# A change to a kernel

A Trainium2 kernel in raw Bass. Each change is traced through the code before it is run; then its result is given, and at the end why.

## The inputs

From the reference program:

~~~python
kernel_name = 'mk_adaln_attn_ffn_d1_seqx_r8_ec3b6a'
~~~

The reference program's inputs, by name, type and shape:

~~~text
x: float32 [8, 128, 256]
cond_2048: float32 [8, 256]
L0_cond_coupling: float32 [256, 256]
L0_cond_bias: float32 [256]
L0_attn_qkv: float32 [256, 768]
L0_attn_o_proj: float32 [256, 256]
L0_attn_gamma: float32 [256]
L0_attn_beta: float32 [256]
L0_cond2_Wq: float32 [16, 128, 8]
L0_cond2_Wk: float32 [16, 128, 8]
L0_cond2_Wv: float32 [16, 128, 8]
L0_cond2_Wo: float32 [128, 128]
L0_ffn_w_gate_up: float32 [2048, 256]
L0_ffn_w_down: float32 [256, 1024]
~~~

## The kernel

This version passes the check below. Parts that the changes do not touch are left out, as marked.

~~~python
from contextlib import ExitStack
import concourse.bass as bass
from concourse import mybir
P = 128
B, T, N = 8, 128, 256
NC = N // P
COLS = NC * B
TOK = B * T
HALF = 512
INTER = 1024
NJ = INTER // P
HEADS, DK = 16, 8
DT = 0.01
EPS_P = 0.08
ALPHA, BETA, CLAMP = 0.7, 0.8, 20.0
P_SHIFT = ALPHA / BETA
E2 = 0.5 * DT * EPS_P
LN_EPS = 1e-5
NEG = -1e30
UNROLL = 8
GATE_UP_COLS = NC * 2 * INTER
W_COLS = GATE_UP_COLS + NJ * N
SPLIT_STEPS = 96
SPLIT_COLS = W_COLS // SPLIT_STEPS
MASKED = -3e38
STEP = [0.5 * DT, 0.5 * DT, DT, DT / 6.0]
LINEAR = [0.5 * DT, 0.5 * DT, DT, 1.0 / 3.0 + DT / 6.0]
CUBIC = [0.5 * DT / 3.0, 0.5 * DT / 3.0, DT / 3.0, DT / 18.0]
ALU = mybir.AluOpType
ACT = mybir.ActivationFunctionType
F32 = mybir.dt.float32
F16 = mybir.dt.float16
F32R = mybir.dt.float32r
U32 = mybir.dt.uint32
AX_X = mybir.AxisListType.X
EXPONENT = 0x7F800000
def fhn_attention_ffn(nc, x_feat, x_tok, cond_feat, cond_row, coupling_t, bias, wq_t, wk_t, wv_t,
                      wo, gamma, beta, wq2_t, wk2_t, wv2_t, wo2, w_gate_up_t, w_down_t, out):
    with ExitStack() as ctx:
        def sb(name, shape, dt=F32):
            return ctx.enter_context(nc.sbuf_tensor(name, shape, dt))
        def sem(name):
            return ctx.enter_context(nc.semaphore(name))
        psum = ctx.enter_context(nc.psum_tensor("psum", [P, 8, HALF], F32))
# ... lines 45 to 69 left out
        cclip = sb("cclip", [1, 1])
        cpow = sb("cpow", [1, 2])
        cscale = sb("cscale", [P, 2])
        cscaled = sb("cscaled", [P, NC, N])
        c_hi = sb("c_hi", [P, NC, N], F16)
        c_lo = sb("c_lo", [P, NC, N], F16)
        gain = sb("gain", [P, 4])
        bias_d = sb("bias_d", [P, NC])
        drive = sb("drive", [P, T + 1, COLS])
        q = sb("q", [P, 4, COLS])
        qc = sb("qc", [P, COLS])
        p1 = sb("p1", [P, COLS])
        pu = sb("pu", [P, COLS])
        ps_ = sb("ps_", [P, COLS])
        p2 = sb("p2", [P, COLS])
        p3 = sb("p3", [P, COLS])
        p4 = sb("p4", [P, COLS])
        y = sb("y", [P, 4, COLS])
        g = sb("g", [P, 4, COLS])
        bq = sb("bq", [P, COLS])
        gp = sb("gp", [P, COLS])
        w = sb("w", [P, 4, COLS])
        drive_now = sb("drive_now", [P, COLS])
        r3 = sb("r3", [P, COLS])
        v1 = sb("v1", [P, COLS])
        v2 = sb("v2", [P, COLS])
        v3 = sb("v3", [P, COLS])
        s1 = sb("s1", [P, COLS])
        s2 = sb("s2", [P, COLS])
        u = sb("u", [P, 4, COLS])
        base = sb("base", [P, 4, COLS])
        th = psum[:, 2, 0:COLS]
        th_hi = sb("th_hi", [P, COLS], F16)
        th_lo = sb("th_lo", [P, COLS], F16)
        trace = sb("trace", [P, T, COLS])
        xn = drive[:, 0:T, :].rearrange("p t c -> p (t c)").rearrange("p (b n) -> p b n", b=B)
        z = trace[:, :, :].rearrange("p t c -> p (t c)").rearrange("p (c n) -> p c n", c=NC)
        wqk = sb("wqk", [P, NC, N])
        wvo = sb("wvo", [P, NC, N])
        resid = sb("resid", [P, B, N])
        stats = sb("stats", [P, B, 6])
        mv = sb("mv", [P, B, 2])
        vare = sb("vare", [P, B])
        std = sb("std", [P, B])
        rstd = sb("rstd", [P, B])
# ... lines 115 to 156 left out
        zeroed = sem("zeroed")
        consts = sem("consts")
        cmax_done = sem("cmax_done")
        ones_done = sem("ones_done")
        cmax_row = sem("cmax_row")
        cpow_all = sem("cpow_all")
        cprep = sem("cprep")
        c_split = sem("c_split")
        bias_done = sem("bias_done")
        drive_done = sem("drive_done")
        gain_done = sem("gain_done")
        q_ready = [sem(f"q_ready{s}") for s in range(4)]
        clip_ready = sem("clip_ready")
        pu_ready = sem("pu_ready")
        hi_ready = [sem(f"hi_ready{s}") for s in range(4)]
        tanh_ready = [sem(f"tanh_ready{s}") for s in range(4)]
        lo_ready = [sem(f"lo_ready{s}") for s in range(4)]
        coupled = [sem(f"coupled{s}") for s in range(4)]
        w_ready = [sem(f"w_ready{s}") for s in range(4)]
        u_ready = [sem(f"u_ready{s}") for s in range(4)]
        base_ready = [sem(f"base_ready{s}") for s in range(4)]
        p_ready = [sem(f"p_ready{s}") for s in range(4)]
        gp_ready = sem("gp_ready")
        bq_ready = sem("bq_ready")
        drive_fed = sem("drive_fed")
        saved = sem("saved")
        w_hi_done = sem("w_hi_done")
        w_split = sem("w_split")
        folded = sem("folded")
        folded_out = sem("folded_out")
        km_done = sem("km_done")
        tq_ready = sem("tq_ready")
        tq_copied = sem("tq_copied")
        resid_done = sem("resid_done")
        stats_done = sem("stats_done")
        mv_done = sem("mv_done")
# ... lines 193 to 242 left out
        @block.sync
        def _(sp):
            sp.dma_start(ct[:, :, :], coupling_t).then_inc(ct_in, 16)
            sp.dma_start(cf[:, :], cond_feat).then_inc(cond_in, 16)
            sp.dma_start(bias_sb[:, :], bias).then_inc(bias_in, 16)
            sp.dma_start(xf[:, :, :], x_feat).then_inc(xf_in, 16)
            for dst, src in ((wqt, wq_t), (wkt, wk_t), (wvt, wv_t), (wo_sb, wo)):
                sp.dma_start(dst[:, :, :], src).then_inc(attn_in, 16)
            for dst, src in ((gam, gamma), (bet, beta)):
                sp.dma_start(dst[:, :], src).then_inc(attn_in, 16)
            sp.dma_start(wq2[:, :], wq2_t).then_inc(w2_in, 16)
            sp.dma_start(wk2[:, :], wk2_t).then_inc(w2_in, 16)
# ... lines 255 to 265 left out
            sp.wait_ge(out_done, 16 * B)
        @block.gpsimd
        def _(pool):
            nc.gpsimd.memset(ident[:, :], 0.0).then_inc(zeroed, 1)
            nc.gpsimd.memset(causal[:, :], 0.0).then_inc(zeroed, 1)
            nc.gpsimd.memset(ones_row[:, :], 1.0).then_inc(ones_done, 1)
            pool.wait_ge(zeroed, 2)
            nc.gpsimd.affine_select(out=ident[:, :], in_=ident[:, :], compare_op=ALU.not_equal, fill=1.0,
                                    base=0, pattern=[[-1, P]], channel_multiplier=1).then_inc(consts, 1)
            nc.gpsimd.affine_select(out=causal[:, :], in_=causal[:, :], compare_op=ALU.is_ge, fill=MASKED,
                                    base=0, pattern=[[-1, T]], channel_multiplier=1).then_inc(consts, 1)
            pool.sem_inc(saved, 1)
            nc.gpsimd.memset(drive[:, T, :], 0.0).then_inc(drive_done, 1)
            pool.wait_ge(drive_done, 3)
            nc.gpsimd.tensor_copy(drive_now[:, :], drive[:, 0, :]).then_inc(drive_fed, 1)
            def step(t):
                pool.wait_ge(bq_ready, t + 1)
                nc.gpsimd.tensor_copy(drive_now[:, :], drive[:, bass.ds(t + 1, 1), :].rearrange("p a c -> p (a c)"))\
                    .then_inc(drive_fed, 1)
                pool.wait_ge(clip_ready, t + 2)
                nc.gpsimd.tensor_copy(trace[:, bass.ds(t, 1), :].rearrange("p a c -> p (a c)"),
                                      qc[:, :]).then_inc(saved, 1)
            with pool.Fori(0, T - SPLIT_STEPS) as t:
                step(t)
            pool.wait_ge(ffn_in, 32)
            with pool.Fori(T - SPLIT_STEPS, T) as t:
                step(t)
                piece = bass.ds((t - (T - SPLIT_STEPS)) * SPLIT_COLS, SPLIT_COLS)
                nc.gpsimd.tensor_copy(w_hi[:, piece], w_ffn[:, piece]).then_inc(w_hi_done, 1)
                pool.wait_ge(w_hi_done, t - (T - SPLIT_STEPS) + 1)
                nc.gpsimd.tensor_tensor(w_lo[:, piece], w_ffn[:, piece], w_hi[:, piece].bitcast(F32),
                                        ALU.subtract).then_inc(w_split, 1)
            pool.wait_ge(hm_in, 16)
            nc.gpsimd.tensor_scalar(km[:, :, :], hm[:, :, :], -1.0, 1.0, ALU.mult, ALU.add).then_inc(km_done, 1)
            pool.wait_ge(km_done, 1)
            nc.gpsimd.tensor_scalar(km[:, :, :], km[:, :, :], NEG, 1.0, ALU.mult, ALU.mult).then_inc(km_done, 1)
            pool.wait_ge(xt_in, 16)
            for i in range(4):
                pool.wait_ge(tq_copied, i + 1)
                nc.gpsimd.tensor_tensor(resid[:, 2 * i:2 * i + 2, :], xt[:, 2 * i:2 * i + 2, :],
                                        qtok[:, 2 * i:2 * i + 2, :], ALU.add).then_inc(resid_done, 1)
        @block.scalar
        def _(act):
            act.wait_ge(xf_in, 16)
            act.wait_ge(bias_done, 2)
            for c in range(NC):
                nc.scalar.activation(drive[:, 0:T, c * B:(c + 1) * B], xf[:, :, c * B:(c + 1) * B],
                                     ACT.Identity, bias=bias_d[:, c:c + 1],
                                     scale=0.5 * DT).then_inc(drive_done, 1)
            with act.Fori(0, T, UNROLL) as t0:
                count = [act.snap(t0 + k) for k in range(1, UNROLL + 1)]
                for now in count:
                    for s in range(4):
                        act.wait_ge(q_ready[s], now)
                        nc.scalar.activation(th_hi[:, :], q[:, s, :], ACT.Tanh).then_inc(hi_ready[s], 1)
                        nc.scalar.activation(th, q[:, s, :], ACT.Tanh).then_inc(tanh_ready[s], 1)
            for i in range(4):
                act.wait_ge(tq_ready, i + 1)
                nc.scalar.activation(qtok[:, 2 * i:2 * i + 2, :].rearrange("p a n -> p (a n)"),
                                     psum[:, i, :], ACT.Copy).then_inc(tq_copied, 1)
            act.wait_ge(folded, 1)
            nc.scalar.activation(wqk[:, :, :].rearrange("p c n -> p (c n)"), psum[:, 4, :], ACT.Copy).then_inc(folded_out, 1)
            nc.scalar.activation(wvo[:, :, :].rearrange("p c n -> p (c n)"), psum[:, 5, :], ACT.Copy).then_inc(folded_out, 1)
            nc.scalar.activation(a2[:, :], psum[:, 6, 0:P], ACT.Copy, scale=DK ** -0.5)
            nc.scalar.activation(wvo2[:, :], psum[:, 6, P:2 * P], ACT.Copy).then_inc(folded_out, 1)
            act.wait_ge(var_done, 1)
            nc.scalar.activation(std[:, :], vare[:, :], ACT.Sqrt).then_inc(std_done, 1)
            act.wait_ge(w_split, SPLIT_STEPS)
            act.wait_ge(attn_in, 16 * 6)
            for i in range(2):
                act.wait_ge(xnt_psum, i + 1)
                nc.scalar.activation(xnt[:, 1, i * HALF:(i + 1) * HALF], psum[:, 6 + i, :], ACT.Identity,
                                     bias=bet[:, 1:2], scale=gam[:, 1:2]).then_inc(xnt_act, 1)
            for i in range(2):
                act.wait_ge(z_psum, 2 * i + 2)
                nc.scalar.activation(z[:, 1, i * HALF:(i + 1) * HALF], psum[:, 2 + i, :],
                                     ACT.Copy).then_inc(z_act, 1)
            for i in range(2):
                act.wait_ge(vo_psum, 2 * i + 2)
                nc.scalar.activation(vo[:, 4 * i + 2:4 * i + 4, :].rearrange("p a n -> p (a n)"),
                                     psum[:, 5 + 2 * i, :], ACT.Copy).then_inc(vo_act, 1)
            for b in range(B):
                act.wait_ge(nmax_done, b // 4 + 1)
                nc.scalar.activation(ex[:, b, :], sm[:, b, :], ACT.Exp, bias=nmax[:, b:b + 1],
                                     accum_out=rsum[:, b:b + 1]).then_inc(ex_done, 1)
            act.wait_ge(ext_psum, 2)
            nc.scalar.activation(ext[:, 4:8, :].rearrange("p a n -> p (a n)"), psum[:, 3, :],
                                 ACT.Copy).then_inc(ext_act, 1)
            for i in range(4):
                act.wait_ge(z2_psum, i + 1)
                nc.scalar.activation(z2[:, 2 * i:2 * i + 2, :].rearrange("p a n -> p (a n)"),
                                     psum[:, i, :], ACT.Copy).then_inc(z2_act, 1)
            for i in range(4):
                act.wait_ge(vo2_psum, i + 1)
                nc.scalar.activation(vo2[:, 2 * i:2 * i + 2, :, :].rearrange("p a c n -> p (a c n)"),
                                     psum[:, 4 + i, :], ACT.Copy).then_inc(vo2_act, 1)
            for b in range(B):
                act.wait_ge(nmax2_done, b + 1)
                if b >= 2:
                    act.wait_ge(ext2_psum, b - 1)
                for c in range(NC):
                    nc.scalar.activation(ex2[:, b % 2, c, :], sm2[:, b % 2, c, :], ACT.Exp,
                                         bias=nmax2[:, b, c:c + 1],
                                         accum_out=sum2[:, b, c:c + 1]).then_inc(ex2_done, 1)
            for n in range(2 * NJ):
                act.wait_ge(gu_psum, n + 1)
                if n >= 2:
                    act.wait_ge(hid_done, 2 * n - 2)
                nc.scalar.activation(sg[:, n % 2, :], psum[:, 4 + 2 * (n % 2), :], ACT.Silu).then_inc(silu_done, 1)
        @block.vector
        def _(dve):
            stt = nc.vector.scalar_tensor_tensor
            dve.wait_ge(ct_in, 16)
            nc.vector.reduce_max(cmax[:, :], ct[:, :, :].rearrange("p c n -> p (c n)"), AX_X,
                                 apply_absolute_value=True).then_inc(cmax_done, 1)
            dve.wait_ge(bias_in, 16)
            nc.vector.tensor_scalar(bias_d[:, :], bias_sb[:, :], -P_SHIFT, 0.5 * DT, ALU.add,
                                    ALU.mult).then_inc(bias_done, 2)
            dve.wait_ge(cmax_row, 1)
            nc.vector.reduce_max(call[:, :], psum[0:1, 3, 0:P], AX_X).then_inc(cprep, 1)
# ... lines 386 to 395 left out
            nc.vector.tensor_scalar(cscaled[:, :, :], ct[:, :, :], cscale[:, 1:2], 2.0 ** 12, ALU.mult,
                                    ALU.mult).then_inc(cprep, 1)
            for s in range(4):
                nc.vector.tensor_scalar(gain[:, s:s + 1], cscale[:, 0:1], STEP[s] * 2.0 ** -13, None,
                                        ALU.mult).then_inc(gain_done, 1)
            dve.wait_ge(cprep, 6)
            nc.vector.tensor_copy(c_hi[:, :, :], cscaled[:, :, :]).then_inc(cprep, 1)
            dve.wait_ge(cprep, 7)
            nc.vector.tensor_tensor(c_lo[:, :, :], cscaled[:, :, :], c_hi[:, :, :],
                                    ALU.subtract).then_inc(c_split, 1)
            dve.wait_ge(cond_in, 16)
            nc.vector.tensor_scalar(p1[:, :], cf[:, :], -P_SHIFT, None, ALU.add).then_inc(p_ready[0], 1)
            nc.vector.tensor_copy(qc[:, :], cf[:, :]).then_inc(clip_ready, 1)
            dve.sem_inc(pu_ready, 1)
            nc.vector.tensor_copy(q[:, 0, :], cf[:, :]).then_inc(q_ready[0], 1)
            dve.wait_ge(gain_done, 4)
            dve.wait_ge(drive_fed, 1)
            def axpy(dst, a, scalar, b, op1=ALU.add):
                return stt(out=dst, in0=a, scalar=scalar, in1=b, op0=ALU.mult, op1=op1)
            def square(s, qs):
                return stt(out=w[:, s, :], in0=qs, scalar=CUBIC[s], in1=qs, op0=ALU.mult,
                           op1=ALU.mult).then_inc(w_ready[s], 1)
            def cubic(s, qs, now):
                dve.wait_ge(w_ready[s], now)
                stt(out=u[:, s, :], in0=w[:, s, :], scalar=LINEAR[s], in1=qs, op0=ALU.subtract,
                    op1=ALU.mult).then_inc(u_ready[s], 1)
            def split_tanh(s, now):
                dve.wait_ge(tanh_ready[s], now)
                nc.vector.tensor_tensor(th_lo[:, :], th, th_hi[:, :], ALU.subtract).then_inc(lo_ready[s], 1)
            def sum_base(s, now):
                dve.wait_ge(u_ready[s], now)
                axpy(base[:, s, :], g[:, s, :], 1.0 / 3.0 if s == 3 else 1.0, u[:, s, :],
                     ALU.subtract).then_inc(base_ready[s], 1)
            def add_coupling(s, now):
                dve.wait_ge(coupled[s], now)
                stt(out=q[:, (s + 1) % 4, :].rearrange("p (c b) -> p c b", c=NC), in0=psum[:, 0:NC, 0:B],
                    scalar=gain[:, s:s + 1], in1=base[:, s, :].rearrange("p (c b) -> p c b", c=NC),
                    op0=ALU.mult, op1=ALU.add).then_inc(q_ready[(s + 1) % 4], 1)
            def stage_one_inputs(now):
                dve.wait_ge(p_ready[0], now)
                axpy(gp[:, :], p1[:, :], -0.5 * DT, drive_now[:, :]).then_inc(gp_ready, 1)
                dve.wait_ge(clip_ready, now)
                square(0, qc[:, :])
                dve.wait_ge(gp_ready, now)
                nc.vector.tensor_tensor(g[:, 0, :], gp[:, :], qc[:, :], ALU.add)
            with dve.Fori(0, T, UNROLL) as t0:
                count = [dve.snap(t0 + k) for k in range(1, UNROLL + 2)]
                for now, after in zip(count, count[1:]):
                    stage_one_inputs(now)
                    split_tanh(0, now)
                    cubic(0, qc[:, :], now)
                    axpy(y[:, 0, :], p1[:, :], -BETA, qc[:, :])
                    sum_base(0, now)
                    dve.wait_ge(base_ready[0], now)
                    nc.vector.tensor_tensor(bq[:, :], qc[:, :], drive_now[:, :], ALU.add).then_inc(bq_ready, 1)
                    add_coupling(0, now)
                    axpy(p2[:, :], y[:, 0, :], E2, p1[:, :])
                    dve.wait_ge(q_ready[1], now)
                    square(1, q[:, 1, :])
                    axpy(g[:, 1, :], y[:, 0, :], -0.5 * DT * E2, g[:, 0, :])
                    axpy(v1[:, :], qc[:, :], -2.0, bq[:, :])
                    cubic(1, q[:, 1, :], now)
                    split_tanh(1, now)
                    axpy(y[:, 1, :], p2[:, :], -BETA, q[:, 1, :])
                    sum_base(1, now)
                    axpy(r3[:, :], bq[:, :], 2.0, qc[:, :], ALU.subtract)
                    dve.wait_ge(base_ready[1], now)
                    nc.vector.tensor_tensor(v2[:, :], v1[:, :], q[:, 1, :], ALU.add)
                    add_coupling(1, now)
                    axpy(p3[:, :], y[:, 1, :], E2, p1[:, :]).then_inc(p_ready[2], 1)
                    dve.wait_ge(q_ready[2], now)
                    square(2, q[:, 2, :])
                    axpy(s1[:, :], y[:, 1, :], 2.0, y[:, 0, :])
                    dve.wait_ge(p_ready[2], now)
                    axpy(g[:, 2, :], p3[:, :], -DT, r3[:, :])
                    cubic(2, q[:, 2, :], now)
                    split_tanh(2, now)
                    dve.wait_ge(drive_fed, after)
                    axpy(y[:, 2, :], p3[:, :], -BETA, q[:, 2, :])
                    sum_base(2, now)
                    dve.wait_ge(base_ready[2], now)
                    axpy(v3[:, :], q[:, 2, :], 2.0, v2[:, :])
                    add_coupling(2, now)
                    axpy(s2[:, :], y[:, 2, :], 2.0, s1[:, :])
                    axpy(p4[:, :], y[:, 2, :], 2.0 * E2, p1[:, :]).then_inc(p_ready[3], 1)
                    dve.wait_ge(q_ready[3], now)
                    square(3, q[:, 3, :])
                    dve.wait_ge(p_ready[3], now)
                    axpy(g[:, 3, :], p4[:, :], -0.5 * DT, v3[:, :])
                    cubic(3, q[:, 3, :], now)
                    split_tanh(3, now)
                    axpy(ps_[:, :], s2[:, :], DT * EPS_P / 6.0, p1[:, :])
                    dve.wait_ge(saved, now)
                    axpy(y[:, 3, :], p4[:, :], -BETA, q[:, 3, :])
                    sum_base(3, now)
                    dve.wait_ge(base_ready[3], now)
                    axpy(pu[:, :], y[:, 3, :], DT * EPS_P / 6.0, ps_[:, :]).then_inc(pu_ready, 1)
                    add_coupling(3, now)
                    dve.wait_ge(pu_ready, after)
                    nc.vector.tensor_scalar(p1[:, :], pu[:, :], -CLAMP - P_SHIFT, CLAMP - P_SHIFT, ALU.max,
                                            ALU.min).then_inc(p_ready[0], 1)
                    dve.wait_ge(q_ready[0], after)
                    nc.vector.tensor_scalar(qc[:, :], q[:, 0, :], -CLAMP, CLAMP, ALU.max,
                                            ALU.min).then_inc(clip_ready, 1)
            for b in range(B):
                dve.wait_ge(tq_copied, b // 2 + 1)
                nc.vector.bn_stats(stats[:, b, :], qtok[:, b, :]).then_inc(stats_done, 1)
            for b in range(B):
                dve.wait_ge(stats_done, b + 1)
                nc.vector.bn_aggr(mv[:, b, :], stats[:, b, :]).then_inc(mv_done, 1)
            dve.wait_ge(mv_done, B)
            nc.vector.tensor_scalar(vare[:, :], mv[:, :, 1], LN_EPS, None, ALU.add).then_inc(var_done, 1)
            dve.wait_ge(std_done, 1)
            nc.vector.reciprocal(rstd[:, :], std[:, :]).then_inc(rstd_done, 1)
            dve.wait_ge(rstd_done, 1)
            for b in range(B):
                nc.vector.tensor_scalar(xn[:, b, :], qtok[:, b, :], mv[:, b, 0:1], rstd[:, b:b + 1],
                                        ALU.subtract, ALU.mult).then_inc(xn_done, 1)
            dve.wait_ge(w_split, SPLIT_STEPS)
            dve.wait_ge(attn_in, 16 * 6)
            for i in range(2):
                dve.wait_ge(xnt_psum, i + 1)
                nc.vector.tensor_scalar(xnt[:, 0, i * HALF:(i + 1) * HALF], psum[:, 4 + i, :], gam[:, 0:1],
                                        bet[:, 0:1], ALU.mult, ALU.add).then_inc(xnt_dve, 1)
            for i in range(2):
                dve.wait_ge(z_psum, 2 * i + 1)
# ... lines 522 to 527 left out
            for i in range(2):
                dve.wait_ge(s_psum, i + 1)
                stt(out=sm[:, 4 * i:4 * i + 4, :], in0=psum[:, i, :].rearrange("p (a n) -> p a n", a=4),
                    scalar=float(N) ** -0.5, in1=causal[:, None, :].to_broadcast([P, 4, T]), op0=ALU.mult,
                    op1=ALU.add).then_inc(sm_done, 1)
                dve.wait_ge(sm_done, i + 1)
                nc.vector.tensor_reduce(nmax[:, 4 * i:4 * i + 4], sm[:, 4 * i:4 * i + 4, :], AX_X, ALU.max,
                                        negate=True).then_inc(nmax_done, 1)
            dve.wait_ge(ex_done, B)
            nc.vector.reciprocal(rinv[:, :], rsum[:, :]).then_inc(rinv_done, 1)
# ... lines 538 to 541 left out
            for b in range(B):
                dve.wait_ge(o_psum, b // 2 + 1)
                stt(out=x1[:, b, :], in0=psum[:, 4 + b // 2, (b % 2) * N:(b % 2 + 1) * N], scalar=rinv[:, b:b + 1],
                    in1=resid[:, b, :], op0=ALU.mult, op1=ALU.add).then_inc(x1_done, 1)
            dve.wait_ge(hm_in, 16)
            for b in range(B):
                dve.wait_ge(x1_done, b + 1)
                nc.vector.tensor_tensor(x1h[:, b, :], x1[:, b, :], hm[:, b, :], ALU.mult).then_inc(x1h_done, 1)
            dve.wait_ge(km_done, 2)
            def masked_max(b):
                dve.wait_ge(s2_psum, b + 1)
                if b >= 2:
                    dve.wait_ge(ex2_done, 2 * (b - 1))
                for c in range(NC):
                    nc.vector.tensor_tensor_reduce(out=sm2[:, b % 2, c, :], in0=psum[:, b % 2, c * N:(c + 1) * N],
                                                   in1=km[:, b, :], scale=1.0, scalar=MASKED, op0=ALU.add,
                                                   op1=ALU.max, accum_out=max2[:, b, c:c + 1]).then_inc(sm2_done, 1)
                dve.wait_ge(sm2_done, 2 * (b + 1))
                nc.vector.tensor_scalar(nmax2[:, b, :], max2[:, b, :], -1.0, None, ALU.mult).then_inc(nmax2_done, 1)
            def turned(b):
                dve.wait_ge(ext2_psum, b + 1)
                nc.vector.tensor_copy(ext2[:, b % 2, :, :].rearrange("p c n -> p (c n)"),
                                      psum[:, 2, :]).then_inc(ext2_done, 1)
                nc.vector.reciprocal(inv2[:, b, :], sum2[:, b, :]).then_inc(inv2_done, 1)
                dve.wait_ge(inv2_done, b + 1)
                nc.vector.tensor_tensor(r2[:, b, :], inv2[:, b, :],
                                        cf[:, :].rearrange("p (c b) -> p b c", c=NC)[:, b, :],
                                        ALU.mult).then_inc(r2_done, 1)
            def weighed(b):
                dve.wait_ge(h_psum, b + 1)
                dve.wait_ge(r2_done, b + 1)
                nc.vector.tensor_tensor(ht_hi[:, :, b * P:(b + 1) * P],
                                        psum[:, 3, 0:2 * P].rearrange("p (c e) -> p c e", c=NC),
                                        r2[:, b, :, None].to_broadcast([P, NC, P]), ALU.mult).then_inc(ht_hi_done, 1)
                dve.wait_ge(ht_hi_done, b + 1)
                for c in range(NC):
                    last = stt(out=ht_lo[:, c, b * P:(b + 1) * P], in0=psum[:, 3, c * P:(c + 1) * P],
                               scalar=r2[:, b, c:c + 1], in1=ht_hi[:, c, b * P:(b + 1) * P].bitcast(F32),
                               op0=ALU.mult, op1=ALU.subtract)
                last.then_inc(h_done, 1)
            def gated(n):
                dve.wait_ge(silu_done, n + 1)
                if n == NJ + 2:
                    dve.wait_ge(y_psum, B // 2)
                elif n >= 3:
                    dve.wait_ge(down_done, n - 2 if n < NJ + 2 else n - 3)
                nc.vector.tensor_tensor(hid_hi[:, n % 3, :], sg[:, n % 2, :],
                                        psum[:, 5 + 2 * (n % 2), :], ALU.mult).then_inc(hid_done, 1)
                nc.vector.tensor_tensor(hid[:, n % 2, :], sg[:, n % 2, :],
                                        psum[:, 5 + 2 * (n % 2), :], ALU.mult).then_inc(hid_done, 1)
                dve.wait_ge(hid_done, 2 * n + 2)
                nc.vector.tensor_tensor(hid_lo[:, n % 3, :], hid[:, n % 2, :], hid_hi[:, n % 3, :].bitcast(F32),
                                        ALU.subtract).then_inc(hid_split, 1)
            def finish(b):
                dve.wait_ge(y_psum, b + 1)
                nc.vector.tensor_tensor(yout[:, b, :], psum[:, b % 4, 0:N],
                                        x1[:, b, :], ALU.add).then_inc(y_done, 1)
            masked_max(0)
            masked_max(1)
# ... lines 601 to 610 left out
            for b in range(B // 2, B):
                finish(b)
        @block.tensor
        def _(pe):
            mm = nc.tensor.matmul
            pe.wait_ge(consts, 1)
            pe.wait_ge(cmax_done, 1)
            nc.tensor.transpose(psum[0:1, 3, 0:P], cmax[:, :], ident[:, :]).then_inc(cmax_row, 1)
            pe.wait_ge(ones_done, 1)
            pe.wait_ge(cprep, 4)
            mm(psum[:, 4, 0:2], ones_row[:, :], cpow[:, :], start=True, stop=True).then_inc(cpow_all, 1)
            pe.wait_ge(c_split, 1)
            def couple(m, part, th_part, start, stop):
                for k in range(NC):
                    last = mm(psum[:, m, 0:B], part[:, k, m * P:(m + 1) * P], th_part[:, k * B:(k + 1) * B],
                              start=(start and k == 0), stop=(stop and k == NC - 1))
                return last
            with pe.Fori(0, T, UNROLL) as t0:
                count = [pe.snap(t0 + k) for k in range(1, UNROLL + 1)]
                for now in count:
                    for s in range(4):
                        pe.wait_ge(hi_ready[s], now)
                        for m in range(NC):
                            couple(m, c_hi, th_hi, True, False)
                            couple(m, c_lo, th_hi, False, False)
                        pe.wait_ge(lo_ready[s], now)
                        for m in range(NC):
                            last = couple(m, c_hi, th_lo, False, True)
                        last.then_inc(coupled[s], 1)
            pe.wait_ge(consts, 1)
            pe.wait_ge(saved, T + 1)
            pe.wait_ge(q_ready[0], T + 1)
            for b in range(B):
                for c in range(NC):
                    last = nc.tensor.transpose(psum[:, b // 2, (b % 2) * N + c * P:(b % 2) * N + (c + 1) * P],
                                               trace[:, :, c * B + b], ident[:, :])
                if b % 2:
                    last.then_inc(tq_ready, 1)
            pe.wait_ge(attn_in, 16 * 6)
            for i, (left, right) in enumerate(((wqt, wkt), (wvt, wo_sb))):
                for m in range(NC):
                    for k in range(NC):
                        last = mm(psum[:, 4 + i, m * N:(m + 1) * N], left[:, k, m * P:(m + 1) * P], right[:, k, :],
                                  start=(k == 0), stop=(k == NC - 1))
            pe.wait_ge(w2_in, 16 * (3 + HEADS))
            mm(psum[:, 6, 0:P], wq2[:, :], wk2[:, :], start=True, stop=True)
            mm(psum[:, 6, P:2 * P], wv2[:, :], wo2_sb[:, :], start=True, stop=True).then_inc(folded, 1)
            pe.wait_ge(folded_out, 3)
            for b in range(B):
# ... lines 660 to 703 left out
            for i in range(4):
                pe.wait_ge(x1_done, 2 * i + 2)
                mm(psum[:, i, :], a2[:, :], x1[:, 2 * i:2 * i + 2, :].rearrange("p a n -> p (a n)"),
                   start=True, stop=True).then_inc(z2_psum, 1)
            pe.wait_ge(x1_done, B)
            for b in range(B):
# ... lines 710 to 712 left out
                if b % 2:
                    last.then_inc(vo2_psum, 1)
            def scores2(b):
                if b == 0:
                    pe.wait_ge(z2_act, 4)
                else:
                    pe.wait_ge(sm2_done, max(2 * (b - 1), 0))
                pe.wait_ge(x1h_done, b + 1)
                for c in range(NC):
                    last = mm(psum[:, b % 2, c * N:(c + 1) * N], z2[:, b, c * P:(c + 1) * P], x1h[:, b, :],
                              start=True, stop=True)
                last.then_inc(s2_psum, 1)
            def turn2(b):
                pe.wait_ge(ex2_done, 2 * b + 2)
                if b >= 1:
                    pe.wait_ge(ext2_done, b)
                for c in range(NC):
                    for k in range(NC):
                        last = nc.tensor.transpose(psum[:, 2, k * N + c * P:k * N + (c + 1) * P],
                                                   ex2[:, b % 2, c, k * P:(k + 1) * P], ident[:, :])
                last.then_inc(ext2_psum, 1)
            def weigh2(b):
                pe.wait_ge(ext2_done, b + 1)
                if b == 0:
                    pe.wait_ge(vo2_act, 4)
                else:
                    pe.wait_ge(h_done, b)
                for c in range(NC):
                    for k in range(NC):
                        last = mm(psum[:, 3, c * P:(c + 1) * P], ext2[:, b % 2, k, c * P:(c + 1) * P],
                                  vo2[:, b, k, :], start=(k == 0), stop=(k == NC - 1))
                last.then_inc(h_psum, 1)
# ... lines 745 to 751 left out
            pe.wait_ge(w_split, SPLIT_STEPS)
            def mm_parts(dst, left, right, first, stop):
                mm(dst, left[0], right[0], start=first, stop=False)
                mm(dst, left[0], right[1], start=False, stop=False)
                return mm(dst, left[1], right[0], start=False, stop=stop)
            def gate_and_up(n):
                j, half = n % NJ, n // NJ
                if n >= 2:
                    pe.wait_ge(hid_done, 2 * n - 2)
                cols = slice(half * HALF, (half + 1) * HALF)
                for gu in range(2):
                    rows = slice(gu * INTER + j * P, gu * INTER + (j + 1) * P)
                    for k in range(NC):
                        last = mm_parts(psum[:, 4 + 2 * (n % 2) + gu, :], [part[:, k, rows] for part in gate_up],
                                        (ht_hi[:, k, cols], ht_lo[:, k, cols]), k == 0, k == NC - 1)
                last.then_inc(gu_psum, 1)
            def down_products(n):
                j, half = n % NJ, n // NJ
                pe.wait_ge(hid_split, n + 1)
# ... lines 771 to 787 left out
def kernel(x, cond_2048, L0_cond_coupling, L0_cond_bias, L0_attn_qkv, L0_attn_o_proj, L0_attn_gamma,
# ... lines 789 to 791 left out
    from concourse.bass_utils import run_bass_kernel_spmd
    def chunks(a):
        a = np.asarray(a)
        a = a.reshape(a.shape[0] // P, P, *a.shape[1:])
        return np.ascontiguousarray(np.moveaxis(a, 0, 1))
# ... lines 797 to 820 left out
    args = [nc.dram_tensor(f"in_{k}", a.shape, mybir.dt.from_np(a.dtype), kind="ExternalInput").ap()
            for k, a in arrays.items()]
    out = nc.dram_tensor("out_y", (B, T, N), F32, kind="ExternalOutput").ap()
# ... lines 824 to 827 left out
~~~

## The check

Each version is built for the chip and then run in the instruction-level simulator with its race detector on. The run must end, and the outputs must be finite and agree with the reference within bounds. A version can fail by a data race, a semaphore race, a deadlock, NaN or inf, wrong values, a read of memory that it has not written, or a refusal by the build. The simulator fills memory that was never written with NaN and refuses most reads of bytes that still belong to an earlier tile.

## Change 1, to the kernel above

~~~diff
--- before.py
+++ after.py
@@ -24,7 +24,7 @@
 SPLIT_COLS = W_COLS // SPLIT_STEPS
 MASKED = -3e38
 STEP = [0.5 * DT, 0.5 * DT, DT, DT / 6.0]
-LINEAR = [0.5 * DT, 0.5 * DT, DT, 1.0 / 3.0 + DT / 6.0]
+LINEAR = [1.0 + 0.5 * DT, 0.5 * DT, DT, 1.0 / 3.0 + DT / 6.0]
 CUBIC = [0.5 * DT / 3.0, 0.5 * DT / 3.0, DT / 3.0, DT / 18.0]
 ALU = mybir.AluOpType
 ACT = mybir.ActivationFunctionType
@@ -79,26 +79,25 @@
         q = sb("q", [P, 4, COLS])
         qc = sb("qc", [P, COLS])
         p1 = sb("p1", [P, COLS])
-        pu = sb("pu", [P, COLS])
-        ps_ = sb("ps_", [P, COLS])
+        pu1, pu2, pu3, pu = [sb(n, [P, COLS]) for n in ("pu1", "pu2", "pu3", "pu")]
         p2 = sb("p2", [P, COLS])
         p3 = sb("p3", [P, COLS])
         p4 = sb("p4", [P, COLS])
         y = sb("y", [P, 4, COLS])
         g = sb("g", [P, 4, COLS])
-        bq = sb("bq", [P, COLS])
         gp = sb("gp", [P, COLS])
         w = sb("w", [P, 4, COLS])
+        half_sum = sb("half_sum", [P, COLS])
         drive_now = sb("drive_now", [P, COLS])
         r3 = sb("r3", [P, COLS])
         v1 = sb("v1", [P, COLS])
         v2 = sb("v2", [P, COLS])
         v3 = sb("v3", [P, COLS])
-        s1 = sb("s1", [P, COLS])
-        s2 = sb("s2", [P, COLS])
         u = sb("u", [P, 4, COLS])
         base = sb("base", [P, 4, COLS])
         th = psum[:, 2, 0:COLS]
+        q_act = psum[:, 3, 0:COLS]
+        coupling_sum = psum[:, :, :].rearrange("p (s b) n -> p s b n", s=2)
         th_hi = sb("th_hi", [P, COLS], F16)
         th_lo = sb("th_lo", [P, COLS], F16)
         trace = sb("trace", [P, T, COLS])
@@ -166,6 +165,7 @@
         drive_done = sem("drive_done")
         gain_done = sem("gain_done")
         q_ready = [sem(f"q_ready{s}") for s in range(4)]
+        act_ready = [q_ready[0]] + [sem(f"act_ready{s}") for s in range(1, 4)]
         clip_ready = sem("clip_ready")
         pu_ready = sem("pu_ready")
         hi_ready = [sem(f"hi_ready{s}") for s in range(4)]
@@ -177,7 +177,9 @@
         base_ready = [sem(f"base_ready{s}") for s in range(4)]
         p_ready = [sem(f"p_ready{s}") for s in range(4)]
         gp_ready = sem("gp_ready")
-        bq_ready = sem("bq_ready")
+        v3_ready = sem("v3_ready")
+        half_sum_ready = sem("half_sum_ready")
+        sums_ready = sem("sums_ready")
         drive_fed = sem("drive_fed")
         saved = sem("saved")
         w_hi_done = sem("w_hi_done")
@@ -279,7 +281,14 @@
             pool.wait_ge(drive_done, 3)
             nc.gpsimd.tensor_copy(drive_now[:, :], drive[:, 0, :]).then_inc(drive_fed, 1)
             def step(t):
-                pool.wait_ge(bq_ready, t + 1)
+                pool.wait_ge(clip_ready, t + 1)
+                pool.wait_ge(drive_fed, t + 1)
+                nc.gpsimd.tensor_tensor(half_sum[:, :], qc[:, :], drive_now[:, :], ALU.add).then_inc(half_sum_ready, 1)
+                nc.gpsimd.tensor_tensor(v1[:, :], drive_now[:, :], qc[:, :], ALU.subtract)
+                pool.wait_ge(half_sum_ready, t + 1)
+                nc.gpsimd.tensor_tensor(r3[:, :], half_sum[:, :], drive_now[:, :], ALU.add).then_inc(sums_ready, 1)
+                pool.wait_ge(sums_ready, t + 1)
+                pool.wait_ge(gp_ready, t + 1)
                 nc.gpsimd.tensor_copy(drive_now[:, :], drive[:, bass.ds(t + 1, 1), :].rearrange("p a c -> p (a c)"))\
                     .then_inc(drive_fed, 1)
                 pool.wait_ge(clip_ready, t + 2)
@@ -316,9 +325,12 @@
                 count = [act.snap(t0 + k) for k in range(1, UNROLL + 1)]
                 for now in count:
                     for s in range(4):
-                        act.wait_ge(q_ready[s], now)
-                        nc.scalar.activation(th_hi[:, :], q[:, s, :], ACT.Tanh).then_inc(hi_ready[s], 1)
-                        nc.scalar.activation(th, q[:, s, :], ACT.Tanh).then_inc(tanh_ready[s], 1)
+                        act.wait_ge(act_ready[s], now)
+                        state = q_act if s else q[:, 0, :]
+                        nc.scalar.activation(th_hi[:, :], state, ACT.Tanh).then_inc(hi_ready[s], 1)
+                        nc.scalar.activation(th, state, ACT.Tanh).then_inc(tanh_ready[s], 1)
+                        if s:
+                            nc.scalar.activation(w[:, s, :], state, ACT.Square, scale=CUBIC[s] ** 0.5).then_inc(w_ready[s], 1)
             for i in range(4):
                 act.wait_ge(tq_ready, i + 1)
                 nc.scalar.activation(qtok[:, 2 * i:2 * i + 2, :].rearrange("p a n -> p (a n)"),
@@ -412,9 +424,6 @@
             dve.wait_ge(drive_fed, 1)
             def axpy(dst, a, scalar, b, op1=ALU.add):
                 return stt(out=dst, in0=a, scalar=scalar, in1=b, op0=ALU.mult, op1=op1)
-            def square(s, qs):
-                return stt(out=w[:, s, :], in0=qs, scalar=CUBIC[s], in1=qs, op0=ALU.mult,
-                           op1=ALU.mult).then_inc(w_ready[s], 1)
             def cubic(s, qs, now):
                 dve.wait_ge(w_ready[s], now)
                 stt(out=u[:, s, :], in0=w[:, s, :], scalar=LINEAR[s], in1=qs, op0=ALU.subtract,
@@ -422,74 +431,71 @@
             def split_tanh(s, now):
                 dve.wait_ge(tanh_ready[s], now)
                 nc.vector.tensor_tensor(th_lo[:, :], th, th_hi[:, :], ALU.subtract).then_inc(lo_ready[s], 1)
-            def sum_base(s, now):
+            def sum_base(s, linear, now):
                 dve.wait_ge(u_ready[s], now)
-                axpy(base[:, s, :], g[:, s, :], 1.0 / 3.0 if s == 3 else 1.0, u[:, s, :],
+                axpy(base[:, s, :], linear, 1.0 / 3.0 if s == 3 else 1.0, u[:, s, :],
                      ALU.subtract).then_inc(base_ready[s], 1)
             def add_coupling(s, now):
                 dve.wait_ge(coupled[s], now)
-                stt(out=q[:, (s + 1) % 4, :].rearrange("p (c b) -> p c b", c=NC), in0=psum[:, 0:NC, 0:B],
-                    scalar=gain[:, s:s + 1], in1=base[:, s, :].rearrange("p (c b) -> p c b", c=NC),
-                    op0=ALU.mult, op1=ALU.add).then_inc(q_ready[(s + 1) % 4], 1)
-            def stage_one_inputs(now):
-                dve.wait_ge(p_ready[0], now)
-                axpy(gp[:, :], p1[:, :], -0.5 * DT, drive_now[:, :]).then_inc(gp_ready, 1)
-                dve.wait_ge(clip_ready, now)
-                square(0, qc[:, :])
-                dve.wait_ge(gp_ready, now)
-                nc.vector.tensor_tensor(g[:, 0, :], gp[:, :], qc[:, :], ALU.add)
+                for dst, ready in ((q_act, act_ready[(s + 1) % 4]), (q[:, (s + 1) % 4, :], q_ready[(s + 1) % 4])):
+                    if s == 3 and dst is q_act:
+                        continue
+                    stt(out=dst.rearrange("p (c b) -> p c b", c=NC), in0=coupling_sum[:, s % 2, 0:NC, 0:B],
+                        scalar=gain[:, s:s + 1], in1=base[:, s, :].rearrange("p (c b) -> p c b", c=NC),
+                        op0=ALU.mult, op1=ALU.add).then_inc(ready, 1)
             with dve.Fori(0, T, UNROLL) as t0:
                 count = [dve.snap(t0 + k) for k in range(1, UNROLL + 2)]
                 for now, after in zip(count, count[1:]):
-                    stage_one_inputs(now)
+                    dve.wait_ge(p_ready[0], now)
+                    axpy(gp[:, :], p1[:, :], -0.5 * DT, drive_now[:, :]).then_inc(gp_ready, 1)
+                    dve.wait_ge(clip_ready, now)
+                    stt(out=w[:, 0, :], in0=qc[:, :], scalar=CUBIC[0], in1=qc[:, :], op0=ALU.mult,
+                        op1=ALU.mult).then_inc(w_ready[0], 1)
                     split_tanh(0, now)
                     cubic(0, qc[:, :], now)
                     axpy(y[:, 0, :], p1[:, :], -BETA, qc[:, :])
-                    sum_base(0, now)
+                    sum_base(0, gp[:, :], now)
+                    nc.vector.tensor_tensor(g[:, 0, :], gp[:, :], qc[:, :], ALU.add)
                     dve.wait_ge(base_ready[0], now)
-                    nc.vector.tensor_tensor(bq[:, :], qc[:, :], drive_now[:, :], ALU.add).then_inc(bq_ready, 1)
+                    axpy(p2[:, :], y[:, 0, :], E2, p1[:, :]).then_inc(p_ready[1], 1)
                     add_coupling(0, now)
-                    axpy(p2[:, :], y[:, 0, :], E2, p1[:, :])
+                    dve.wait_ge(p_ready[1], now)
+                    axpy(g[:, 1, :], y[:, 0, :], -0.5 * DT * E2, g[:, 0, :])
                     dve.wait_ge(q_ready[1], now)
-                    square(1, q[:, 1, :])
-                    axpy(g[:, 1, :], y[:, 0, :], -0.5 * DT * E2, g[:, 0, :])
-                    axpy(v1[:, :], qc[:, :], -2.0, bq[:, :])
+                    axpy(y[:, 1, :], p2[:, :], -BETA, q[:, 1, :])
+                    split_tanh(1, now)
                     cubic(1, q[:, 1, :], now)
-                    split_tanh(1, now)
-                    axpy(y[:, 1, :], p2[:, :], -BETA, q[:, 1, :])
-                    sum_base(1, now)
-                    axpy(r3[:, :], bq[:, :], 2.0, qc[:, :], ALU.subtract)
+                    axpy(pu1[:, :], y[:, 0, :], DT * EPS_P / 6.0, p1[:, :])
+                    sum_base(1, g[:, 1, :], now)
+                    dve.wait_ge(sums_ready, now)
+                    axpy(p3[:, :], y[:, 1, :], E2, p1[:, :]).then_inc(p_ready[2], 1)
                     dve.wait_ge(base_ready[1], now)
                     nc.vector.tensor_tensor(v2[:, :], v1[:, :], q[:, 1, :], ALU.add)
                     add_coupling(1, now)
-                    axpy(p3[:, :], y[:, 1, :], E2, p1[:, :]).then_inc(p_ready[2], 1)
-                    dve.wait_ge(q_ready[2], now)
-                    square(2, q[:, 2, :])
-                    axpy(s1[:, :], y[:, 1, :], 2.0, y[:, 0, :])
                     dve.wait_ge(p_ready[2], now)
                     axpy(g[:, 2, :], p3[:, :], -DT, r3[:, :])
+                    dve.wait_ge(q_ready[2], now)
+                    axpy(y[:, 2, :], p3[:, :], -BETA, q[:, 2, :])
+                    split_tanh(2, now)
                     cubic(2, q[:, 2, :], now)
-                    split_tanh(2, now)
                     dve.wait_ge(drive_fed, after)
-                    axpy(y[:, 2, :], p3[:, :], -BETA, q[:, 2, :])
-                    sum_base(2, now)
+                    axpy(pu2[:, :], y[:, 1, :], DT * EPS_P / 3.0, pu1[:, :])
+                    sum_base(2, g[:, 2, :], now)
+                    axpy(p4[:, :], y[:, 2, :], 2.0 * E2, p1[:, :]).then_inc(p_ready[3], 1)
                     dve.wait_ge(base_ready[2], now)
-                    axpy(v3[:, :], q[:, 2, :], 2.0, v2[:, :])
+                    axpy(v3[:, :], q[:, 2, :], 2.0, v2[:, :]).then_inc(v3_ready, 1)
                     add_coupling(2, now)
-                    axpy(s2[:, :], y[:, 2, :], 2.0, s1[:, :])
-                    axpy(p4[:, :], y[:, 2, :], 2.0 * E2, p1[:, :]).then_inc(p_ready[3], 1)
+                    dve.wait_ge(v3_ready, now)
+                    axpy(g[:, 3, :], p4[:, :], -0.5 * DT, v3[:, :])
                     dve.wait_ge(q_ready[3], now)
-                    square(3, q[:, 3, :])
-                    dve.wait_ge(p_ready[3], now)
-                    axpy(g[:, 3, :], p4[:, :], -0.5 * DT, v3[:, :])
+                    axpy(y[:, 3, :], p4[:, :], -BETA, q[:, 3, :])
+                    split_tanh(3, now)
                     cubic(3, q[:, 3, :], now)
-                    split_tanh(3, now)
-                    axpy(ps_[:, :], s2[:, :], DT * EPS_P / 6.0, p1[:, :])
                     dve.wait_ge(saved, now)
-                    axpy(y[:, 3, :], p4[:, :], -BETA, q[:, 3, :])
-                    sum_base(3, now)
+                    axpy(pu3[:, :], y[:, 2, :], DT * EPS_P / 3.0, pu2[:, :])
+                    sum_base(3, g[:, 3, :], now)
                     dve.wait_ge(base_ready[3], now)
-                    axpy(pu[:, :], y[:, 3, :], DT * EPS_P / 6.0, ps_[:, :]).then_inc(pu_ready, 1)
+                    axpy(pu[:, :], y[:, 3, :], DT * EPS_P / 6.0, pu3[:, :]).then_inc(pu_ready, 1)
                     add_coupling(3, now)
                     dve.wait_ge(pu_ready, after)
                     nc.vector.tensor_scalar(p1[:, :], pu[:, :], -CLAMP - P_SHIFT, CLAMP - P_SHIFT, ALU.max,
@@ -620,9 +626,9 @@
             pe.wait_ge(cprep, 4)
             mm(psum[:, 4, 0:2], ones_row[:, :], cpow[:, :], start=True, stop=True).then_inc(cpow_all, 1)
             pe.wait_ge(c_split, 1)
-            def couple(m, part, th_part, start, stop):
+            def couple(s, m, part, th_part, start, stop):
                 for k in range(NC):
-                    last = mm(psum[:, m, 0:B], part[:, k, m * P:(m + 1) * P], th_part[:, k * B:(k + 1) * B],
+                    last = mm(coupling_sum[:, s % 2, m, 0:B], part[:, k, m * P:(m + 1) * P], th_part[:, k * B:(k + 1) * B],
                               start=(start and k == 0), stop=(stop and k == NC - 1))
                 return last
             with pe.Fori(0, T, UNROLL) as t0:
@@ -631,11 +637,11 @@
                     for s in range(4):
                         pe.wait_ge(hi_ready[s], now)
                         for m in range(NC):
-                            couple(m, c_hi, th_hi, True, False)
-                            couple(m, c_lo, th_hi, False, False)
+                            couple(s, m, c_hi, th_hi, True, False)
+                            couple(s, m, c_lo, th_hi, False, False)
                         pe.wait_ge(lo_ready[s], now)
                         for m in range(NC):
-                            last = couple(m, c_hi, th_lo, False, True)
+                            last = couple(s, m, c_hi, th_lo, False, True)
                         last.then_inc(coupled[s], 1)
             pe.wait_ge(consts, 1)
             pe.wait_ge(saved, T + 1)
~~~

### Trace

**Step 1. The hunks, in order.**
- `LINEAR[0]` gains 1.0.
- Buffers: `ps_`, `bq`, `s1`, `s2` go; `pu1`, `pu2`, `pu3`, `half_sum` come. `q_act` names PSUM bank 3, columns 0 to 15. `coupling_sum` views the eight banks as two groups of four.
- Semaphores: `act_ready[1..3]`, `v3_ready`, `half_sum_ready` and `sums_ready` come; `bq_ready` goes. `act_ready[0]` is `q_ready[0]`.
- GpSimd computes `half_sum`, `v1`, `r3` before refilling `drive_now`.
- ScalarE reads `q_act` for s = 1 to 3 and writes `w[:, s, :]` by Square.
- VectorE: `square` and `stage_one_inputs` go, `sum_base` takes its linear term, `add_coupling` writes twice, and the step is reordered.
- TensorE: `couple` alternates bank groups by `s % 2`.

**Step 2. Is the arithmetic unchanged?** Before, base 0 was `gp + qc - (w0 - 0.5*DT)*qc`. Now it is `gp - (w0 - 1 - 0.5*DT)*qc`, which is the same.
- Old `v1 = -2*qc + (qc + drive)`; new `v1 = drive_now - qc`. Equal.
- Old `r3 = 2*(qc + drive) - qc`; new `half_sum + drive_now = qc + 2*drive`. Equal.
- With k = `DT*EPS_P/6`, the old sum was p1 + k(y0 + 2y1 + 2y2) + k·y3. The new chain adds k·y0, 2k·y1, 2k·y2, k·y3, because `DT*EPS_P/3` is 2k.
- Square with scale `CUBIC[s] ** 0.5` gives `CUBIC[s]*q*q`. All entries are positive.
Only rounding differs.

**Step 3. Bank map.** With s=2 the groups are banks 0–3 and 4–7. Stages 0 and 2 accumulate in banks 0 and 1, stages 1 and 3 in banks 4 and 5. `th` is bank 2 and `q_act` is bank 3. Each m has its own bank, so the `start` of m=1 cannot clear the bits of m=0, by the zero-region rule in the Trainium skill's PSUM page.

**Step 4. Can two engines meet in one bank?** In `add_coupling(0)`, VectorE reads banks 0 and 1 and writes bank 3, incrementing `act_ready[1]`. ScalarE then reads bank 3 and writes bank 2 while VectorE's second instruction still reads banks 0 and 1, with its output in SBUF. `hi_ready[1]` releases TensorE into banks 4 and 5. All are disjoint.

TensorE returns to banks 0 and 1 at stage 2, after `hi_ready[2]`, which needs `act_ready[2]` from `add_coupling(1)`. That follows both stage-0 reads on VectorE's queue, which the PSUM page calls strict FIFO. At stage 3 the `continue` skips `q_act`: VectorE reads banks 4 and 5, and the next stage 0 writes banks 0 and 1. No pair meets.

**Step 5. Is `q_act` overwritten while ScalarE still reads it?** ScalarE's last read for stage s is Square, with `.then_inc(w_ready[s], 1)`. VectorE runs `cubic(s)`, which waits on `w_ready[s]`, before `add_coupling(s)`. For the write in `add_coupling(0)`, the previous readers belong to stage 3 of the preceding step, and `cubic(3)` waited for them. In the first trip the old content of bank 3 is the transpose row read under `cmax_row` by VectorE itself, far earlier. The `w_ready[s]` wait closes this.

**Step 6. Are `th`, `th_hi` and `th_lo` safe with ScalarE starting earlier?** `act_ready[s+1]` follows `dve.wait_ge(coupled[s], now)`. `coupled[s]` is attached to the last TensorE product and needs `lo_ready[s]`, so the readers of all three have finished. For s=3 `q_ready[0]` plays that part.

**Step 7. Semaphore counts.** `q_ready[0]` is 1 at the start and t+2 after step t, so step t waits for t+1. `act_ready[1..3]` and `w_ready[s]` count one per step, each from one engine: `w_ready[0]` from VectorE, the rest from ScalarE. `saved` starts at 1; `clip_ready` starts at 1. No semaphore gains a second competing producer.

**Step 8. GpSimd, trips 0, 60 and 127.** At t=0 `clip_ready` and `drive_fed` are 1. `half_sum` and `v1` run; `half_sum_ready` ≥ 1 guards `r3`; `sums_ready` becomes 1. `gp_ready` ≥ 1 comes from VectorE's first instruction of the step, and only then is `drive_now` refilled, making `drive_fed` 2. At t=60 the values are 61; at t=127 they are 128, and the refill reads `drive[:, 128, :]`, memset earlier. GpSimd touches SBUF only.

Does `sums_ready` cover `v1`, which has no increment? The Trainium skill's GPSIMD page says each core starts the next instruction after its share of the present one, and completion needs every core. So `r3` completed means `v1` completed. `v1` reads the inputs, not another new result.

**Step 9. WAR against GpSimd.** `v1` and `r3` are rewritten at t+1 after `clip_ready` ≥ t+2, which VectorE raises after reading both. `qc` is overwritten by VectorE after its `sums_ready` wait, and the older trace copy is covered by `saved`: at step index 1, `saved` ≥ 2 means trace copy 0 is done. `drive_now` has one VectorE reader left, `gp`, guarded by `gp_ready`. These close.

**Step 10. VectorE read-after-write.** The Vector page warns that the drain does not make this safe, so each needs a wait.
- `sum_base(0)` reads `gp`: `u_ready[0]` belongs to a later instruction on the FIFO.
- `p2` reads `y0`: `base_ready[0]`, raised after `y0`.
- `g1` reads `g0`: `p_ready[1]`, raised by `p2` after `g0`.
- `y1` reads `p2`: the same wait. `p3` reads `y1`: `u_ready[1]`.
- `v2` reads `v1`: `sums_ready`. `g2` reads `p3`: `p_ready[2]`.
- `pu2` reads `pu1`: `base_ready[1]`. `v3` reads `v2`: `q_ready[2]`.
- `p4` reads `y2`: `u_ready[2]`. `g3` reads `p4` and `v3`: `v3_ready`; `p4` precedes `v3`.
- `pu3` reads `pu2`: `base_ready[2]`. `pu` reads `pu3` and `y3`: `base_ready[3]`.
Every removed wait has a successor.

**Step 11. Can it hang?** VectorE's `sums_ready` wait needs GpSimd, which needs only `clip_ready` and `drive_fed` already raised. `gp_ready` precedes VectorE's waits. In the last 96 trips GpSimd does split work after `saved`, waiting only on itself; VectorE is delayed, not blocked. ScalarE's w for s ≥ 1 needs only `act_ready`. No cycle forms.

**Step 12. Legality.** `add_coupling` has one PSUM tensor input, a `gain` scalar in SBUF and an fp32 PSUM output; `split_tanh` has one PSUM input. ScalarE reads fp32 PSUM. SBUF growth is zero: four tiles in, four out.

**Step 13. Exit.** TensorE overwrites banks 0–3 after `saved` ≥ 129 and `q_ready[0]` ≥ 129, which follow the last reads of banks 2 and 3 and of banks 4 and 5. The left-out setup reading bank 4 precedes `c_split` as far as printed.

**Step 14. Forecast.** No fault was found. The riskiest access is VectorE's overwrite of `q_act` beneath ScalarE's Square; `dve.wait_ge(w_ready[s], now)` closes it. The unincremented `v1` is next, closed by `sums_ready`. A pass is expected.

Verdict before the run: it passes the check (chance of passing: 88 in 100).

### Result

The version passed the check.

## Why change 1 passed

A near version failed with a data race:

~~~text
RaceCondition: Single-core race (core 0)
READ(g) without proper synchronization with prior op WRITE(g) which is DVE instruction #22, but this READ is only synchronized with DVE instructions through #21.
Prior Instruction I-539 : DVE TensorTensor wait:S[gp_ready]>=R[DVE_tmp_528] out=[dt.float32@g_set:[[64, 128], [1, 16]]] in=[dt.float32@gp_set:[[16, 128], [1, 16]], dt.float32@qc_set:[[16, 128], [1, 16]]] op=AluOpType.add 
[cut]
~~~

From that version to this one (the hunks that bear on the fault; 6 others are left out):

~~~diff
--- before.py
+++ after.py
@@ -25,5 +25,5 @@
 MASKED = -3e38
 STEP = [0.5 * DT, 0.5 * DT, DT, DT / 6.0]
-LINEAR = [0.5 * DT, 0.5 * DT, DT, 1.0 / 3.0 + DT / 6.0]
+LINEAR = [1.0 + 0.5 * DT, 0.5 * DT, DT, 1.0 / 3.0 + DT / 6.0]
 CUBIC = [0.5 * DT / 3.0, 0.5 * DT / 3.0, DT / 3.0, DT / 18.0]
 ALU = mybir.AluOpType
@@ -429,7 +432,7 @@
                 dve.wait_ge(tanh_ready[s], now)
                 nc.vector.tensor_tensor(th_lo[:, :], th, th_hi[:, :], ALU.subtract).then_inc(lo_ready[s], 1)
-            def sum_base(s, now):
+            def sum_base(s, linear, now):
                 dve.wait_ge(u_ready[s], now)
-                axpy(base[:, s, :], g[:, s, :], 1.0 / 3.0 if s == 3 else 1.0, u[:, s, :],
+                axpy(base[:, s, :], linear, 1.0 / 3.0 if s == 3 else 1.0, u[:, s, :],
                      ALU.subtract).then_inc(base_ready[s], 1)
             def add_coupling(s, now):
@@ -447,49 +450,51 @@
                     axpy(gp[:, :], p1[:, :], -0.5 * DT, drive_now[:, :]).then_inc(gp_ready, 1)
                     dve.wait_ge(clip_ready, now)
-                    square(0, qc[:, :])
+                    stt(out=w[:, 0, :], in0=qc[:, :], scalar=CUBIC[0], in1=qc[:, :], op0=ALU.mult,
+                        op1=ALU.mult).then_inc(w_ready[0], 1)
                     split_tanh(0, now)
                     cubic(0, qc[:, :], now)
-                    dve.wait_ge(gp_ready, now)
+                    axpy(y[:, 0, :], p1[:, :], -BETA, qc[:, :])
+                    sum_base(0, gp[:, :], now)
                     nc.vector.tensor_tensor(g[:, 0, :], gp[:, :], qc[:, :], ALU.add)
-                    axpy(y[:, 0, :], p1[:, :], -BETA, qc[:, :])
-                    sum_base(0, now)
                     dve.wait_ge(base_ready[0], now)
-                    nc.vector.tensor_tensor(bq[:, :], qc[:, :], drive_now[:, :], ALU.add).then_inc(bq_ready, 1)
+                    axpy(p2[:, :], y[:, 0, :], E2, p1[:, :]).then_inc(p_ready[1], 1)
                     add_coupling(0, now)
-                    axpy(p2[:, :], y[:, 0, :], E2, p1[:, :])
+                    dve.wait_ge(p_ready[1], now)
                     axpy(g[:, 1, :], y[:, 0, :], -0.5 * DT * E2, g[:, 0, :])
+                    dve.wait_ge(q_ready[1], now)
+                    axpy(y[:, 1, :], p2[:, :], -BETA, q[:, 1, :])
                     split_tanh(1, now)
                     cubic(1, q[:, 1, :], now)
-                    axpy(y[:, 1, :], p2[:, :], -BETA, q[:, 1, :])
-                    axpy(v1[:, :], qc[:, :], -2.0, bq[:, :])
-                    sum_base(1, now)
-                    axpy(r3[:, :], bq[:, :], 2.0, qc[:, :], ALU.subtract)
+                    axpy(pu1[:, :], y[:, 0, :], DT * EPS_P / 6.0, p1[:, :])
+                    sum_base(1, g[:, 1, :], now)
+                    dve.wait_ge(sums_ready, now)
+                    axpy(p3[:, :], y[:, 1, :], E2, p1[:, :]).then_inc(p_ready[2], 1)
                     dve.wait_ge(base_ready[1], now)
                     nc.vector.tensor_tensor(v2[:, :], v1[:, :], q[:, 1, :], ALU.add)
                     add_coupling(1, now)
-                    axpy(p3[:, :], y[:, 1, :], E2, p1[:, :]).then_inc(p_ready[2], 1)
-                    axpy(s1[:, :], y[:, 1, :], 2.0, y[:, 0, :])
+                    dve.wait_ge(p_ready[2], now)
+                    axpy(g[:, 2, :], p3[:, :], -DT, r3[:, :])
+                    dve.wait_ge(q_ready[2], now)
+                    axpy(y[:, 2, :], p3[:, :], -BETA, q[:, 2, :])
                     split_tanh(2, now)
                     cubic(2, q[:, 2, :], now)
-                    dve.wait_ge(p_ready[2], now)
-                    axpy(g[:, 2, :], p3[:, :], -DT, r3[:, :])
                     dve.wait_ge(drive_fed, after)
-                    axpy(y[:, 2, :], p3[:, :], -BETA, q[:, 2, :])
-                    sum_base(2, now)
+                    axpy(pu2[:, :], y[:, 1, :], DT * EPS_P / 3.0, pu1[:, :])
+                    sum_base(2, g[:, 2, :], now)
+                    axpy(p4[:, :], y[:, 2, :], 2.0 * E2, p1[:, :]).then_inc(p_ready[3], 1)
                     dve.wait_ge(base_ready[2], now)
-                    axpy(v3[:, :], q[:, 2, :], 2.0, v2[:, :])
+                    axpy(v3[:, :], q[:, 2, :], 2.0, v2[:, :]).then_inc(v3_ready, 1)
                     add_coupling(2, now)
-                    axpy(p4[:, :], y[:, 2, :], 2.0 * E2, p1[:, :]).then_inc(p_ready[3], 1)
-                    axpy(s2[:, :], y[:, 2, :], 2.0, s1[:, :])
+                    dve.wait_ge(v3_ready, now)
+                    axpy(g[:, 3, :], p4[:, :], -0.5 * DT, v3[:, :])
+                    dve.wait_ge(q_ready[3], now)
+                    axpy(y[:, 3, :], p4[:, :], -BETA, q[:, 3, :])
                     split_tanh(3, now)
                     cubic(3, q[:, 3, :], now)
-                    dve.wait_ge(p_ready[3], now)
-                    axpy(g[:, 3, :], p4[:, :], -0.5 * DT, v3[:, :])
                     dve.wait_ge(saved, now)
-                    axpy(y[:, 3, :], p4[:, :], -BETA, q[:, 3, :])
-                    sum_base(3, now)
-                    axpy(ps_[:, :], s2[:, :], DT * EPS_P / 6.0, p1[:, :])
+                    axpy(pu3[:, :], y[:, 2, :], DT * EPS_P / 3.0, pu2[:, :])
+                    sum_base(3, g[:, 3, :], now)
                     dve.wait_ge(base_ready[3], now)
-                    axpy(pu[:, :], y[:, 3, :], DT * EPS_P / 6.0, ps_[:, :]).then_inc(pu_ready, 1)
+                    axpy(pu[:, :], y[:, 3, :], DT * EPS_P / 6.0, pu3[:, :]).then_inc(pu_ready, 1)
                     add_coupling(3, now)
                     dve.wait_ge(pu_ready, after)
~~~

The near version broke at the stage-0 use of VectorE's own fresh results.

In the near version, `nc.vector.tensor_tensor(g[:, 0, :], gp[:, :], qc[:, :], ALU.add)` stood after `cubic(0, qc[:, :], now)`, and `sum_base(0, now)` then read `g[:, 0, :]` behind only `dve.wait_ge(u_ready[s], now)`. `u_ready[0]` is raised by `cubic`, one instruction before that write. This matches the message: the write is DVE #22, the read synchronized through #21. The reading instruction is cut, but in the printed order `sum_base(0)` is the first to read that write.

Here `sum_base(0, gp[:, :], now)` reads `gp`, written well before `u_ready[0]`, and `LINEAR[0]` takes the missing `qc` as its added 1.0. `g[:, 0, :]` is written afterwards and read first by the `g[:, 1, :]` axpy. That read follows `dve.wait_ge(p_ready[1], now)`, raised by the `p2` axpy, which comes after the write.

In the earlier passing kernel, `stage_one_inputs` wrote `g[:, 0, :]` ahead of `cubic`, so `u_ready[0]` covered it.

The rule, from the message, is that a wait covers VectorE's instructions only up to the one that raised it. The Vector page likewise says the DRAIN does not make a same-engine read-after-write safe, though it measured that one intervening VectorE op, as `y` is here, removes the stale read; the near version on a chip: not run.

The trace in hindsight. Step 10 decided it: "`sum_base(0)` reads `gp`: `u_ready[0]` belongs to a later instruction" and "`g1` reads `g0`: `p_ready[1]`" are two of the links that the new order needs. Of these two the near version lacked only the cover for the read in `sum_base(0)`; its `g1` read followed `dve.wait_ge(base_ready[0], now)`, which there was raised after the `g[:, 0, :]` write. Step 14 nevertheless ranked `q_act` as riskiest.

Step 1, "`add_coupling` writes twice", is false for s = 3, where `continue` leaves one write; step 4 has it right.

Step 11, GpSimd "needs only `clip_ready` and `drive_fed`", is false. It also waits for its own `half_sum_ready`, and before trip 32 for `pool.wait_ge(ffn_in, 32)`. The DMAs raising `ffn_in` are in left-out lines. Its "`gp_ready` precedes VectorE's waits" is too broad: `dve.wait_ge(p_ready[0], now)`, on VectorE's own result, stands before the `gp` axpy.

Step 13 rested on left-out lines for the bank 4 read. The result settles these waits and the `v1` ordering in the simulator only.

To carry over. When same-engine VectorE instructions are reordered, check that each wait guarding a read of a VectorE result is raised by the writer or a later VectorE compute instruction, or by an instruction that waited for one of these, not by one that now precedes the write.
